# A change to a kernel

A Trainium2 kernel in Tile for eight cores. Each change is traced through the code before it is run; then its result is given, and at the end why.

## The inputs

From the reference program:

~~~python
kernel_name = 'mk_prb_d1_jaxref_r8_0d6f52'
_drawn_inputs = setup_float32
def setup_float32(seed: int=0):
    np.random.seed(seed)
    _w = jnp.asarray
    def _L0_attn_setup():
        import jax, jax.numpy as jnp
        import numpy as np
        DIM_IN, DIM_K, DIM_V, N_QUERY = (128, 128, 128, 8)
        def _kaiming_uniform(key, shape):
            fan_in = shape[-2] if len(shape) > 1 else shape[-1]
            gain = 1.0 / np.sqrt(3.0)
            bound = gain * np.sqrt(3.0 / fan_in)
            return jax.random.uniform(key, shape, jnp.float32, -bound, bound)
        key = jax.random.key(0)
        kx, kq, kk, kv, ko = jax.random.split(key, 5)
        x = jax.random.normal(kx, (4, 256, DIM_IN), dtype=jnp.float32)
        proj_q = _kaiming_uniform(kq, (N_QUERY, DIM_IN, DIM_K))
        proj_k = _kaiming_uniform(kk, (DIM_IN, DIM_K))
        proj_v = _kaiming_uniform(kv, (DIM_IN, DIM_V))
        proj_o = _kaiming_uniform(ko, (N_QUERY, DIM_IN, DIM_V))
        return {'x': x, 'proj_q': proj_q, 'proj_k': proj_k, 'proj_v': proj_v, 'proj_o': proj_o}
    _L0_attn_in = _L0_attn_setup()
    def _L0_ffn_setup():
        import jax, jax.numpy as jnp
        import numpy as np
        A, M, H = (4, 128, 128)
        E, N = (8, 512)
        key = jax.random.key(0)
        kx, k1, k2 = jax.random.split(key, 3)
        x = jax.random.normal(kx, (A, M, H), dtype=jnp.float32)
        w1 = jax.random.normal(k1, (E, H, N), dtype=jnp.float32) * 0.02
        w2 = jax.random.normal(k2, (E, N, H), dtype=jnp.float32) * 0.02
        return {'x': x, 'w1': w1, 'w2': w2}
    _L0_ffn_in = _L0_ffn_setup()
    _d = {'L0_attn_x': _L0_attn_in['x'], 'L0_attn_proj_q': _L0_attn_in['proj_q'], 'L0_attn_proj_k': _L0_attn_in['proj_k'], 'L0_attn_proj_v': _L0_attn_in['proj_v'], 'L0_attn_proj_o': _L0_attn_in['proj_o'], 'L0_ffn_w1': _L0_ffn_in['w1'], 'L0_ffn_w2': _L0_ffn_in['w2']}
    _x0 = _d['L0_attn_x']
    _d['L0_attn_x'] = jax.random.normal(jax.random.fold_in(jax.random.key(0), 1), (8, 1024, 128), dtype=_x0.dtype)
    del _x0
    return _d
def setup_float32(seed=0):
    import zlib
    import numpy as np
    out = dict(_drawn_inputs(seed))
    spreads = {}
    factors = {}
    for name, (base, spread) in spreads.items():
        noise = np.random.default_rng([zlib.crc32(name.encode()), seed]).standard_normal(out[name].shape)
        drawn = base * np.exp(spread * noise) if base else spread * noise
        out[name] = jnp.asarray(drawn.astype(out[name].dtype))
    for name, factor in factors.items():
        out[name] = (out[name] * factor).astype(out[name].dtype)
    return out
def setup_inputs():
    return {k: jnp.asarray(v).astype(jnp.bfloat16) for k, v in setup_float32(0).items()}
~~~

## The kernel

This version passes the check below.

~~~python
from contextlib import ExitStack
import concourse.bass as bass
from concourse import mybir
from concourse.libnrt import PhysicalAddress, get_dma_mask_from_physical, logical_to_physical_core_id
from concourse.masks import make_identity
BF = mybir.dt.bfloat16
F32 = mybir.dt.float32
ACT = mybir.ActivationFunctionType
ALU = mybir.AluOpType
ET = mybir.EngineType
CORES = ("core_a", "core_b", "hbm")
NH = 8
NB = 8
CB = 2
NC = 5
CQ = CB * 128
SHIFT = 65.0
LIMIT = 1.0
AX = mybir.AxisListType.X
GROUP = [list(range(8))]
def input_shard_spec():
    return {
        "L0_attn_x": (CORES, None, None),
        "L0_ffn_w1": (CORES, None, None),
        "L0_ffn_w2": (CORES, None, None),
    }
def kernel(tc, ins, outs):
    nc = tc.nc
    x = ins["L0_attn_x"][0].rearrange("(p j) d -> p j d", j=NB)
    wq, wk = ins["L0_attn_proj_q"], ins["L0_attn_proj_k"]
    wv, wo = ins["L0_attn_proj_v"], ins["L0_attn_proj_o"]
    w1, w2 = ins["L0_ffn_w1"][0], ins["L0_ffn_w2"][0]
    out = outs[0][:, :, :].rearrange("r (p j) d -> p r (j d)", j=NB)
    x_last = ins["L0_attn_x"][0].rearrange("(h i j) d -> i h j d", h=2, j=NB)
    out_last = outs[0][:, :, :].rearrange("r (h i j) d -> i r h (j d)", h=2, j=NB)
    with ExitStack() as ctx:
        const = ctx.enter_context(tc.sbuf_pool(name="const", bufs=1))
        ptp = ctx.enter_context(tc.sbuf_pool(name="ptp", bufs=5))
        small = ctx.enter_context(tc.sbuf_pool(name="small", bufs=4))
        ring = ctx.enter_context(tc.psum_pool(name="ring", bufs=1))
        def ctile(shape, dt, name):
            return const.tile(shape, dt, name=name)
        xt = ctile([128, NB, 128], BF, "xt")
        xr = ctile([128, 2, 128], BF, "xr")
        xl = ctile([128, 2, 128], BF, "xl")
        wk_t = ctile([128, 128], BF, "wk_t")
        wv_t = ctile([128, 128], BF, "wv_t")
        wo_t = ctile([128, 4, 2, 128], BF, "wo_t")
        wq_t = ctile([128, NH, 128], BF, "wq_t")
        w1_t = ctile([128, 512], BF, "w1_t")
        w2_t = ctile([128, 4, 128], BF, "w2_t")
        wor = wo[:, :, :].rearrange("(a two) d v -> a (two d) v", two=2).rearrange("a (p e) v -> p a e v", e=2)
        wqr = wq[:, :, :].rearrange("h d k -> d h k")
        nc.sync.dma_start(out=xt[:, 0:4], in_=x[:, 0:4])
        nc.scalar.dma_start(out=wv_t[:], in_=wv[:, :])
        nc.sync.dma_start(out=wo_t[:], in_=wor)
        nc.scalar.dma_start(out=xt[:, 4:8], in_=x[:, 4:8])
        nc.scalar.preload_act_table_set("natural_log_exp_and_others")
        nc.sync.dma_start(out=wk_t[:], in_=wk[:, :])
        nc.sync.dma_start(out=wq_t[:, 0:4], in_=wqr[:, 0:4])
        nc.sync.dma_start(out=wq_t[:, 4:8], in_=wqr[:, 4:8])
        for e in range(2):
            nc.gpsimd.dma_start(out=xr[64 * e:64 * e + 64], in_=x_last[:, :, 6 + e])
        nc.sync.dma_start(out=w1_t[:], in_=w1[:, :])
        nc.sync.dma_start(out=w2_t[:], in_=w2[:, :].rearrange("(c n) h -> n c h", n=128))
        warm = ctile([128, 512], BF, "warm")
        nc.vector.memset(warm[:], 0.0)
        eps_t = ctile([128, 1], F32, "eps_t")
        nc.vector.memset(eps_t[:], 1e-5)
        ident = ctile([128, 128], BF, "ident")
        make_identity(nc, ident[:])
        va = ctile([128, NB, NH, 130], BF, "va")
        nc.gpsimd.memset(va[:, :, :, 128:129], 1.0)
        ones = ctile([128, 1], BF, "ones")
        nc.vector.memset(ones[:], 1.0)
        mean_w = ctile([128, 1], BF, "mean_w")
        nc.vector.memset(mean_w[:], 1.0 / 128)
        xn = ctile([128, NB, 128], BF, "xn")
        xnT = ctile([128, NB, 128], BF, "xnT")
        xnTf = xnT[:].rearrange("p j t -> p (j t)")
        kT = ctile([128, NB, 128], BF, "kT")
        qT = ctile([128, NH, 1024], BF, "qT")
        sq = ctile([128, NH, 1024], BF, "sq")
        sqk = ctile([128, 1024], BF, "sqk")
        safe = ctile([128, 5], F32, "safe")
        good = ctile([128, 1], mybir.dt.int32, "good")
        xbar = ctile([128, 1], BF, "xbar")
        nkbar = ctile([128, 1], F32, "nkbar")
        yacc = ctile([128, NB, 128], F32, "yacc")
        yout = ctile([128, NB, 128], BF, "yout")
        every = ctile([128, 3, 8, CQ], BF, "every")
        every_last = ctile([64, 2, 8, CQ], BF, "every_last")
        woT = ctile([128, 1152], BF, "woT")
        bw = ctile([128, NH, 128], BF, "bw")
        ge = ctile([128, 128], BF, "ge")
        gall = ctile([128, 8, 128], BF, "gall")
        g_t = ctile([128, 128], BF, "g_t")
        def slot(dt=F32):
            turn[0] += 1
            tag = f"slot{turn[0] % 3}"
            return ring.tile([128, 1024], dt, name=tag, tag=tag)
        def acc_slot(dt=F32):
            turn[1] += 1
            tag = f"acc{turn[1] % 2}"
            return ring.tile([128, 512 if dt == F32 else 1024], dt, name=tag, tag=tag)
        turn = [0, 0]
        def flat(ap):
            return ap.rearrange("p a b -> p (a b)")
        cc = ctx.enter_context(tc.collective(replica_groups=GROUP, shared_outs=[gall[:], every[:], every_last[:]], sems=1 + NC))
        ctx.enter_context(tc.manual_schedule(engines={ET.PE, ET.Activation, ET.DVE, ET.SP, ET.Pool}))
        st = ctile([128, NB, 6], F32, "st")
        mv = ctile([128, NB, 2], F32, "mv")
        lnv = ctile([128, NB], F32, "lnv")
        rstd = ctile([128, NB], F32, "rstd")
        def stats(js):
            for j in js:
                nc.vector.bn_stats(st[:, j], xt[:, j])
        def aggr(js):
            for j in js:
                nc.vector.bn_aggr(mv[:, j], st[:, j])
        def deviation(js):
            sl = slice(js[0], js[-1] + 1)
            nc.scalar.activation(lnv[:, sl], mv[:, sl, 1], ACT.Ln, bias=eps_t[:])
            nc.scalar.activation(rstd[:, sl], lnv[:, sl], ACT.Exp, scale=-0.5)
        def apply(js, eng=None):
            for j in js:
                (eng or nc.vector).tensor_scalar(xn[:, j], xt[:, j], mv[:, j, 0:1], rstd[:, j:j + 1],
                                                 ALU.subtract, ALU.mult)
        def transposes(u, js, first=False):
            if first:
                xps[u] = acc_slot(BF)
            for j in js:
                i = j - 4 * u
                nc.tensor.transpose(xps[u][:, i * 128:(i + 1) * 128], xn[:, j], ident[:])
        def evac_transposes(u):
            nc.vector.tensor_copy(xnTf[:, u * 512:(u + 1) * 512], xps[u][:, 0:512])
        xps = {}
        def evac_to(eng, dst, src):
            if eng == "a":
                nc.scalar.copy(dst, src)
            else:
                nc.vector.tensor_copy(dst, src)
        def wo_transposes(u):
            ps = acc_slot(BF)
            if u == 0:
                nc.tensor.transpose(ps[:, 0:128], wv_t[:], ident[:])
            for i in range(4):
                nc.tensor.transpose(ps[:, 128 + i * 128:256 + i * 128], wo_t[:, 2 * u + i // 2, i % 2], ident[:])
            if u == 0:
                nc.scalar.copy(woT[:, 0:640], ps[:, 0:640])
            else:
                nc.scalar.copy(woT[:, 640:1152], ps[:, 128:640])
        def bw_half(u, ps):
            rhs = woT[:, 128 + u * 512:640 + u * 512].rearrange("v (a e p) -> v a p e", a=2, e=2)
            nc.tensor.matmul(ps[:, 0:512], woT[:, 0:128], rhs, start=True, stop=True)
            evac_to("v" if u else "a", flat(bw[:, 4 * u:4 * u + 4]), ps[:, 0:512])
        ps = slot()
        for i in range(7):
            nc.tensor.matmul(ps[:, 0:512], warm[:, 0:128], warm[:], start=True, stop=True)
        stats([0, 1])
        aggr([0, 1])
        deviation([0, 1])
        stats([2, 3])
        aggr([2, 3])
        deviation([2, 3])
        wo_transposes(0)
        wo_transposes(1)
        apply([1], nc.gpsimd)
        apply([0])
        kps = slot()
        nc.tensor.matmul(kps[:, 0:1], xn[:, 0], mean_w[:], start=True, stop=True)
        stats([4])
        apply([2, 3])
        nc.vector.tensor_copy(xbar[:], kps[:, 0:1])
        transposes(0, [0, 2, 3, 1], True)
        nc.tensor.matmul(kps[:, 1:2], wk_t[:], xbar[:], start=True, stop=True)
        stats([5, 6, 7])
        evac_transposes(0)
        nc.vector.tensor_scalar(nkbar[:], kps[:, 1:2], -1.0, None, ALU.mult)
        bw_half(0, slot())
        aggr([4, 5, 6, 7])
        deviation([4, 5, 6, 7])
        D = 3
        items = []
        def keys(u, ps, eng):
            nc.tensor.matmul(ps, wk_t[:], xnTf[:, u * 512:(u + 1) * 512], start=True, stop=True)
            if eng == "a":
                nc.scalar.activation(flat(kT[:, 4 * u:4 * u + 4]), ps, ACT.Identity, bias=nkbar[:])
            else:
                nc.vector.tensor_scalar(flat(kT[:, 4 * u:4 * u + 4]), ps, nkbar[:], None, ALU.add)
        def square(eng, dst, src):
            eng.tensor_tensor(dst, src, src, ALU.mult)
        def q_item(c, u, eng, sq_eng=None):
            def fill(ps):
                for i in range(4):
                    nc.tensor.matmul(ps[:, i * CQ:(i + 1) * CQ], wq_t[:, 4 * u + i],
                                     xnTf[:, c * CQ:(c + 1) * CQ] if c < 3 else
                                     flat(xl[:]),
                                     start=True, stop=True)
            def evac(ps):
                q = qT[:, 4 * u:4 * u + 4, c * CQ:(c + 1) * CQ]
                evac_to(eng, q, ps[:].rearrange("p (h q) -> p h q", h=4))
                if sq_eng:
                    square(sq_eng, sq[:, 4 * u:4 * u + 4, c * CQ:(c + 1) * CQ], q)
            items.append((fill, evac, None))
        def v_item(g, t, eng):
            def fill(ps):
                for i in range(4):
                    nc.tensor.matmul(ps[:, i * 256:(i + 1) * 256], xnT[:, 4 * t + i], flat(bw[:, 2 * g:2 * g + 2]),
                                     start=True, stop=True)
            def evac(ps):
                evac_to(eng, va[:, 4 * t:4 * t + 4, 2 * g:2 * g + 2, 0:128],
                        ps[:].rearrange("p (j h d) -> p j h d", j=4, h=2))
            items.append((fill, evac, None))
        def run(item):
            ps = slot()
            item[0](ps)
            item[1](ps)
        nm = ctile([128, 6], BF, "nm")
        nmax = ctile([128, 6], F32, "nmax")
        def norms(ps, col, blocks, at=0, start=True):
            groups = blocks if isinstance(blocks[0], list) else [blocks]
            spans = []
            for g in groups:
                for i, b in enumerate(g):
                    nc.tensor.matmul(ps[:, at + i:at + i + 1], b, ones[:], start=start, stop=True,
                                     skip_group_check=not start)
                spans.append((at, at + len(g)))
                at += len(g)
            for i, (lo, hi) in enumerate(spans):
                nc.vector.reduce_max(nm[:, col + i:col + i + 1], ps[:, lo:hi], axis=AX)
        def decide(ps, cols, at=0, start=True):
            n = len(cols)
            for i, c in enumerate(cols):
                nc.tensor.matmul(ps[:, at + i * 128:at + 128 + i * 128], nm[:, c:c + 1].to_broadcast([128, 128]),
                                 ident[:], start=start, stop=True, skip_group_check=not start)
            nc.vector.reduce_max(nmax[:, cols[0]:cols[-1] + 1],
                                 ps[:, at:at + n * 128].rearrange("p (k t) -> p k t", k=n), axis=AX)
        def verdict(k, q, key):
            nc.vector.tensor_scalar(safe[:, k:k + 1], nmax[:, q:q + 1], nmax[:, key:key + 1], LIMIT, ALU.mult, ALU.is_le)
        def q_squares(h0, h1, c):
            return [sq[:, h, q * 128:(q + 1) * 128] for h in range(h0, h1) for q in range(c * CB, (c + 1) * CB)]
        def larger_squares(c):
            cols = slice(c * CQ, (c + 1) * CQ)
            nc.vector.tensor_tensor(sq[:, 0:4, cols], sq[:, 0:4, cols], sq[:, 4:8, cols], ALU.max)
            nc.vector.tensor_tensor(sq[:, 0:2, cols], sq[:, 0:2, cols], sq[:, 2:4, cols], ALU.max)
        SPARE = CB * 129
        hooks = {}
        def bound_hooks(k, blocks, at, then):
            def last(acc):
                decide(acc, [k + 1], SPARE + 64, False)
                verdict(k, k + 1, 0)
            hooks[at] = lambda acc: norms(acc, k + 1, blocks, SPARE, False)
            hooks[then] = last
        accs = {}
        def blocks_of(c):
            return [2 * c, 2 * c + 1] if c < 3 else [c + 3]
        def s_item(h, c, s, pieces=1):
            state = {}
            blocks = blocks_of(c)
            w = 128 * len(blocks)
            kbs = range(s * 4, s * 4 + 4) if c < 3 else range(NB)
            def fill(ps):
                for i, kb in enumerate(kbs):
                    nc.tensor.matmul(ps[:, i * w:(i + 1) * w], kT[:, kb], qT[:, h, blocks[0] * 128:blocks[0] * 128 + w],
                                     start=True, stop=True)
            def evac(ps):
                state["pt"] = pt = ptp.tile([128, 1024], BF, name="pt", tag="pt")
                k = 4 if c > 1 else 3 if c else 2 if h >= 4 else s
                n = 1024 // pieces
                for i in range(pieces):
                    nc.scalar.activation(pt[:, i * n:(i + 1) * n], ps[:, i * n:(i + 1) * n], ACT.Exp, bias=-SHIFT,
                                         scale=1.0 if c > 2 or (c == 2 and h > D - 2) else safe[:, k:k + 1])
            def post():
                pt = state["pt"]
                if kbs[0] == 0:
                    accs[h, c] = slot() if (h, c) == (NH - 1, NC - 1) else acc_slot()
                acc = accs[h, c]
                for i, kb in enumerate(kbs):
                    for qb in range(len(blocks)):
                        nc.tensor.matmul(acc[:, qb * 129:(qb + 1) * 129], pt[:, i * w + qb * 128:i * w + (qb + 1) * 128],
                                         va[:, kb, h, 0:129], start=(kb == 0 and qb == 0),
                                         stop=(kb == NB - 1 and qb == len(blocks) - 1), skip_group_check=True)
                if (h, c, s) in hooks:
                    hooks[h, c, s](acc)
                if kbs[-1] == NB - 1:
                    finish(h, c)
            items.append((fill, evac, post))
        def ffn_fill(ps):
            for j in range(NB):
                nc.tensor.matmul(ps[:, j * 128:(j + 1) * 128], xnT[:, j] if j < 6 else xl[:, j - 6], g_t[:],
                                 start=True, stop=True)
        def ffn_item():
            def evac(ps):
                nc.vector.tensor_tensor(flat(yacc[:, 0:CB]), ps[:, 0:CQ], flat(yacc[:, 0:CB]), ALU.add)
                nc.vector.tensor_tensor(flat(yacc[:, CB:6]), ps[:, CQ:768], flat(xt[:, CB:6]), ALU.add)
                nc.vector.tensor_tensor(flat(yacc[:, 6:8]), ps[:, 768:1024], flat(xr[:]), ALU.add)
            items.append((ffn_fill, evac, None))
        def slow_path():
            kept = list(turn)
            turn[0] += 1
            turn[1] += 1
            ps = slot()
            ffn_fill(ps)
            nc.vector.tensor_tensor(flat(yacc[:, 0:6]), ps[:, 0:768], flat(xt[:, 0:6]), ALU.add)
            nc.vector.tensor_tensor(flat(yacc[:, 6:8]), ps[:, 768:1024], flat(xr[:]), ALU.add)
            m = ctile([128, 1], F32, "slow_m")
            r = ctile([128, 1], F32, "slow_r")
            pb = ctile([128, NB, 128], BF, "slow_p")
            pT = ctile([128, NB, 128], BF, "slow_pT")
            vh = ctile([128, NB, 130], BF, "slow_v")
            qh = ctile([128, 1024], BF, "slow_q")
            qb = ctile([128, 128], BF, "slow_qb")
            with tc.For_i(0, NH) as h:
                nc.vector.tensor_copy(vh[:, :, 0:129], va[:, :, bass.ds(h, 1), 0:129].rearrange("p k o d -> p k (o d)"))
                nc.vector.tensor_copy(qh[:], qT[:, bass.ds(h, 1), :].rearrange("p o q -> p (o q)"))
                with tc.For_i(0, NB) as b:
                    nc.vector.tensor_copy(qb[:], qh[:, bass.ds(b * 128, 128)])
                    turn[0] = kept[0] + 1
                    ps = slot()
                    for u in range(2):
                        nc.tensor.matmul(ps[:, u * 512:(u + 1) * 512], qb[:], flat(kT[:, 4 * u:4 * u + 4]),
                                         start=True, stop=True)
                    nc.vector.reduce_max(m[:], ps[:], axis=AX, negate=True)
                    nc.scalar.activation(flat(pb[:]), ps[:], ACT.Exp, bias=m[:])
                    pp = slot(BF)
                    for kb in range(NB):
                        nc.tensor.transpose(pp[:, kb * 128:(kb + 1) * 128], pb[:, kb], ident[:])
                    nc.vector.tensor_copy(flat(pT[:]), pp[:])
                    acc = acc_slot()
                    for kb in range(NB):
                        nc.tensor.matmul(acc[:, 0:129], pT[:, kb], vh[:, kb, 0:129],
                                         start=(kb == 0), stop=(kb == NB - 1))
                    nc.vector.reciprocal(r[:], acc[:, 128:129])
                    y = yacc[:, bass.ds(b, 1)].rearrange("p o d -> p (o d)")
                    nc.vector.scalar_tensor_tensor(y, acc[:, 0:128], r[:], y, ALU.mult, ALU.add)
            nc.vector.tensor_copy(yout[:, 0:2 * CB], yacc[:, 0:2 * CB])
            turn[:] = kept
            nc.gpsimd.memset(kT[:], 0.0)
            nc.gpsimd.memset(va[:, :, :, 0:128], 0.0)
        def finish(h, c):
            acc = accs.pop((h, c))
            blocks = blocks_of(c)
            n = len(blocks)
            rl = small.tile([128, CB], F32, name="rl", tag="rl")
            a = acc[:, 0:n * 129].rearrange("p (j d) -> p j d", j=n)
            nc.vector.reciprocal(rl[:, 0:n], a[:, :, 128])
            for i, b in enumerate(blocks):
                prev = xt[:, b] if c == 0 and h == 0 else yacc[:, b]
                nc.vector.scalar_tensor_tensor(yout[:, b] if h == NH - 1 else yacc[:, b],
                                               a[:, i, 0:128], rl[:, i:i + 1], prev, ALU.mult, ALU.add)
            if h == NH - 1 and c > 1:
                gather(c)
        def ffn_weights(ps):
            w1T = ctile([128, 4, 128], BF, "w1T")
            for c in range(4):
                nc.tensor.transpose(ps[:, c * 128:(c + 1) * 128], w1_t[:, c * 128:(c + 1) * 128], ident[:])
            nc.vector.tensor_copy(flat(w1T[:]), ps[:, 0:512])
            def second():
                ps = slot()
                for c in range(4):
                    nc.tensor.matmul(ps[:, 0:128], w1T[:, c], w2_t[:, c], start=(c == 0), stop=(c == 3))
                nc.vector.tensor_copy(ge[:], ps[:, 0:128])
                inc = cc.remote_dma_broadcast_einops(gall[:], ge[:], remote_sem=cc.sems[0], repeat="R p f -> S p R f")
                cc.wait_inc(cc.sems[0], inc, acquire=[gall[:]])
            def third():
                gs = ctile([128, 4, 128], F32, "gs")
                nc.gpsimd.tensor_tensor(gs[:], gall[:, 0:4], gall[:, 4:8], ALU.add)
                nc.gpsimd.tensor_tensor(gs[:, 0:2], gs[:, 0:2], gs[:, 2:4], ALU.add)
                nc.gpsimd.tensor_tensor(g_t[:], gs[:, 0], gs[:, 1], ALU.add)
            second.third = third
            return second
        def gather(c):
            cols = slice(c * CQ, (c + 1) * CQ)
            if c < 3:
                own = [(flat(yout[:, c * CB:(c + 1) * CB]), out[:, 0, cols], lambda r: every[:, c, r])]
                got, rest = every[:, c], out[:, 1:8, cols]
            else:
                last = slice(6 * 128, 8 * 128)
                got, rest = every_last[:, c - 3], out_last[:, 1:8, c - 3, last]
                own = []
                for e in range(2):
                    at = slice((6 + e) * 128, (7 + e) * 128)
                    own.append((yout[64 * e:64 * e + 64, c + 3], out_last[:, 0, c - 3, at],
                                lambda r, e=e: every_last[:, c - 3, r, e * 128:(e + 1) * 128]))
            for mine, place, _ in own:
                nc.sync.dma_start(out=place, in_=mine)
            for arm in tc.SwitchCoreId([ET.Pool, ET.SP], n=256):
                rank = arm.logical % 8
                phys = [logical_to_physical_core_id(arm.logical - rank + r, arm.node_id_4) for r in range(8)]
                root = [p for p in range(128) if physical(p, arm.node_id_4) == arm.logical - rank][0]
                masks = {}
                for r in range(1, 8):
                    p = [p for p in range(128) if physical(p, arm.node_id_4) == arm.logical - rank + r][0]
                    masks[r] = get_dma_mask_from_physical(p, root)
                if rank == 0:
                    total = sum(bin(m).count("1") for m in masks.values()) * len(own)
                    cc.wait_inc(cc.sems[1 + c], total, acquire=[got])
                    nc.sync.dma_start(out=rest, in_=got[:, 1:8])
                else:
                    pa = PhysicalAddress.from_phys(root, node_id=arm.node_id_4)
                    for mine, _, place in own:
                        cc.remote_dma(place(rank), mine, remote_sem=cc.sems[1 + c],
                                      pid=pa.pnc, routing_id=pa.rid, dma_engine_mask=masks[rank])
        def physical(p, node):
            from concourse.libnrt import physical_to_logical_core_id
            return physical_to_logical_core_id(p, node)
        def held(item):
            item()
            fill, evac, post = items.pop()
            ps = slot()
            fill(ps)
            return lambda: evac(ps), post
        keys(0, acc_slot()[:], "v")
        square(nc.gpsimd, sqk[:, 0:512], flat(kT[:, 0:4]))
        first_q, _ = held(lambda: q_item(0, 0, "a"))
        first_q()
        apply([4, 5, 6, 7])
        first_v, _ = held(lambda: v_item(0, 0, "a"))
        second_v, _ = held(lambda: v_item(1, 0, "a"))
        transposes(1, [4, 5, 6, 7], True)
        square(nc.vector, sq[:, 0:4, 0:CQ], qT[:, 0:4, 0:CQ])
        evac_transposes(1)
        first_v()
        second_v()
        s00, p00 = held(lambda: s_item(0, 0, 0))
        bps = acc_slot()
        norms(bps, 1, [[sqk[:, i * 128:(i + 1) * 128] for i in range(4)], q_squares(0, 4, 0)])
        keys(1, acc_slot()[:], "a")
        decide(bps, [1, 2], 128)
        verdict(0, 2, 1)
        third_v, _ = held(lambda: v_item(0, 1, "v"))
        s00()
        square(nc.gpsimd, sqk[:, 512:1024], flat(kT[:, 4:8]))
        s10, p10 = held(lambda: s_item(1, 0, 0))
        third_v()
        turn[1] += 1
        second = ffn_weights(acc_slot(BF))
        s10()
        s20, p20 = held(lambda: s_item(2, 0, 0))
        s20()
        turn[1] += 1
        norms(bps, 0, [sqk[:, 512 + i * 128:640 + i * 128] for i in range(4)], 64)
        p00()
        decide(bps, [0], 384)
        nc.vector.tensor_tensor(nmax[:, 0:1], nmax[:, 0:1], nmax[:, 1:2], ALU.max)
        verdict(1, 2, 0)
        s01, p01 = held(lambda: s_item(0, 0, 1))
        s01()
        p10()
        s11, p11 = held(lambda: s_item(1, 0, 1))
        s11()
        q4, _ = held(lambda: q_item(0, 1, "v", nc.gpsimd))
        q4()
        p01()
        v3, _ = held(lambda: v_item(1, 1, "a"))
        v3()
        p11()
        s21, p21 = held(lambda: s_item(2, 0, 1))
        s21()
        p20()
        items.append((None, None, p21))
        bound_hooks(2, q_squares(4, 8, 0), (2, 0, 1), (3, 0, 0))
        s_item(3, 0, 0)
        v_item(2, 0, "a")
        s_item(3, 0, 1)
        v_item(2, 1, "v")
        s_item(4, 0, 0)
        q_item(1, 0, "v", nc.gpsimd)
        s_item(4, 0, 1)
        q_item(1, 1, "v", nc.gpsimd)
        s_item(5, 0, 0)
        v_item(3, 0, "a")
        s_item(5, 0, 1)
        v_item(3, 1, "v")
        s_item(6, 0, 0)
        s_item(6, 0, 1)
        bound_hooks(3, q_squares(0, 2, 1), (6, 0, 0), (6, 0, 1))
        hooks[5, 0, 1] = lambda acc: larger_squares(1)
        s_item(7, 0, 0)
        ffn_item()
        s_item(7, 0, 1)
        nc.gpsimd.tensor_copy(xl[:].rearrange("p h (e i) -> p h e i", e=2),
                              xnT[:, 6:8].rearrange("p e (h i) -> p h e i", h=2))
        long_from = len(items)
        for h in range(NH):
            s_item(h, 1, 0)
            if h < 4:
                q_item(2 + h // 2, h % 2, "va"[h % 2], nc.gpsimd)
            s_item(h, 1, 1)
        bound_hooks(4, q_squares(0, 2, 2) + q_squares(0, 2, 3), (5, 1, 0), (6, 1, 0))
        hooks[3, 1, 0] = lambda acc: larger_squares(2)
        hooks[4, 1, 0] = lambda acc: larger_squares(3)
        more = hooks[6, 1, 0]
        def last_decision(acc):
            more(acc)
            nc.vector.tensor_reduce(safe[:, 4:5], safe[:], axis=AX, op=ALU.min)
            nc.vector.tensor_copy(good[:], safe[:, 4:5])
        hooks[6, 1, 0] = last_decision
        check_at = len(items) - 1 + D
        for h in range(NH):
            s_item(h, 2, 0)
            s_item(h, 2, 1)
        long_to = len(items)
        for c in (3, 4):
            for h in range(NH):
                s_item(h, c, 0, 2 if c == 4 and h == NH - 1 else 1)
        n = len(items)
        posted = 0
        for i in range(n + 2):
            if i < n and items[i][0]:
                fill, evac, _ = items[i]
                ps = slot()
                fill(ps)
                evac(ps)
            lag = 2 if i < long_from or i >= long_to else D
            while posted <= i - lag:
                if items[posted][2]:
                    items[posted][2]()
                posted += 1
            if i == check_at:
                ok = nc.values_load(good[0:1, 0:1], min_val=0, max_val=1)
                with tc.If(ok == 0, preferred_fallthrough_block=False):
                    slow_path()
                gather(0)
                gather(1)
            if i == 0:
                bw_half(1, slot())
            if i == 1:
                second()
            if i == 5:
                second.third()
~~~

## The check

Each version is built for the chip and then run in the instruction-level simulator with its race detector on. The run must end, and the outputs must be finite and agree with the reference within bounds. A version can fail by a data race, a semaphore race, a deadlock, NaN or inf, wrong values, a read of memory that it has not written, or a refusal by the build. The simulator fills memory that was never written with NaN and refuses most reads of bytes that still belong to an earlier tile. Tile gives a tile its slot at its first write; tiles of one tag take their slots in the order in which the code first writes them, while other ready work may be reordered; a deadlock over slots is found when the kernel is built. The race detector takes semaphore waits and drains, with what follows from them, as order. Queue order serves between TensorE's matmuls and transposes, except in the row-tile case below; on another engine it does not order a compute instruction's write after an earlier compute instruction's read, whatever the distance. It also counts as data races, when nothing orders them, two engines on one PSUM bank and 32-partition quadrant, reads included; two matmuls from different row tiles of one tiling mode into one bank and quadrant; and two Pool instructions in which different Q7 cores both read or both write the same 16 partitions, the cores being counted from each operand's start partition. A wait on an engine's compute instruction covers its earlier compute instructions. Most reads of SBUF or PSUM bytes last written under another tensor's name are refused, padding included.

## Change 1, to the kernel above

~~~diff
--- before.py
+++ after.py
@@ -15,7 +15,7 @@
 NC = 5
 CQ = CB * 128
 SHIFT = 65.0
-LIMIT = 1.0
+LIMIT = 125.0 ** 2
 AX = mybir.AxisListType.X
 GROUP = [list(range(8))]
 def input_shard_spec():
@@ -465,6 +465,7 @@
         v_item(2, 0, "a")
         s_item(3, 0, 1)
         v_item(2, 1, "v")
+        long_from = len(items)
         s_item(4, 0, 0)
         q_item(1, 0, "v", nc.gpsimd)
         s_item(4, 0, 1)
@@ -474,15 +475,14 @@
         s_item(5, 0, 1)
         v_item(3, 1, "v")
         s_item(6, 0, 0)
+        ffn_item()
         s_item(6, 0, 1)
         bound_hooks(3, q_squares(0, 2, 1), (6, 0, 0), (6, 0, 1))
         hooks[5, 0, 1] = lambda acc: larger_squares(1)
         s_item(7, 0, 0)
-        ffn_item()
         s_item(7, 0, 1)
         nc.gpsimd.tensor_copy(xl[:].rearrange("p h (e i) -> p h e i", e=2),
                               xnT[:, 6:8].rearrange("p e (h i) -> p h e i", h=2))
-        long_from = len(items)
         for h in range(NH):
             s_item(h, 1, 0)
             if h < 4:
~~~

### Trace

1. The hunks, in order.
 - `LIMIT = 125.0 ** 2`: alters the scalar that `verdict` compares against, so it touches `safe` columns 0..4, `good` and the `tc.If` branch.
 - `long_from = len(items)` now stands before `s_item(4, 0, 0)`: alters the lag of posts in the item loop, so it touches `ptp` buffers, acc tags and hook timing.
 - `ffn_item()` moves between `s_item(6, 0, 0)` and `s_item(6, 0, 1)`: renumbers items and touches a `slot` tag, `yacc`, `xl` and `g_t`.
 - The old `long_from` line is removed.

2. LIMIT. `verdict` forms `nmax[q]*nmax[key] <= LIMIT`, where both are largest squared norms. Weights lie within ±1/sqrt(128), so an entry of q or k has variance about 128/384 = 1/3 and a squared norm is near 43. A maximum around 80 gives a product near 6400, below 15625. The verdicts become 1, `good` becomes 1 and the slow path is skipped. Does the fast path stay finite? A product within the limit bounds scores by 125, so the exponent is at most 60. Typical scores have deviation near 4, so exponents lie around -45 to -85, inside normal fp32 and bf16 range. Nothing fails there.

3. Item numbers after the change. `held` pops what it appends, so the list begins with p21 at 0. Then s300 1, v20 2, s301 3, v21 4; `long_from` = 5. Next s400 5, q10 6, s401 7, q11 8, s500 9, v30 10, s501 11, v31 12, s600 13, ffn 14, s601 15, s700 16, s701 17, s(0,1,0) 18, q_item(2,0) 19, s(0,1,1) 20. In the passing version s601 was 14, s700 15, ffn 16 and `long_from` 18.

4. Do five `pt` buffers suffice at lag 3? At trip i the evac of i comes before post(i-3), so at most items i-3..i are live: four. The tag has `bufs=5`, so it fits.

5. Is ffn at 14 early for its inputs? `second()` runs at i=1 and `second.third()` at i=5, so `g_t` is written. `xl` is copied before the loop. `yacc[:, 0:CB]` is first written by `finish(0, 0)` in `p01`, before the loop. These reads are covered.

6. Hook for column 2. `hooks[2,0,1]` runs with post 0 at i=2, and `hooks[3,0,0]` with post 1 at i=3, which writes `safe[:, 2:3]`. Its first reader is s400's evac at i=5. Both posts precede `long_from`, so the column is written in time.

7. Hook for column 3. `bound_hooks(3, q_squares(0, 2, 1), (6, 0, 0), (6, 0, 1))` places `verdict(3, 4, 0)` in the post of s601. The reader is any c == 1 item: `k = 4 if c > 1 else 3 if c else ...`, so `scale=safe[:, 3:4]`. The first is item 18. Which comes first?
 - In the loop, `fill(ps)` and `evac(ps)` of item i come before `while posted <= i - lag`.
 - At i=17 the lag is 3, so posts reach 14.
 - At i=18 evac(18) emits the Exp reading `safe[:, 3:4]`, and only then does post 15 (s601) run `last(acc)` and write that column.
 - In the passing version s601 was item 14, its lag was 2, and its post ran at i=16, two trips before the read.

8. Does anything else write that column first? `safe` is a `ctile` with no memset; only `verdict` and the final minimum into column 4 write it. Columns 0, 1 and 2 are written earlier, so the tile has its slot, but the four bytes per partition of column 3 are untouched. Tile derives dependencies from the written order of accesses, so the later write becomes a write after the read, not a producer for it. The Exp therefore reads never-written bytes on every schedule.

9. Other hooks. `larger_squares(1)` runs with post 11 at i=14, after q11's squares at item 8; the norms run with post 13 at i=16. Column 4's hooks sit within c == 1 items, where lag 3 already applied, and keep their distances. Those orders hold.

10. Weighing. The one certain fault is the scale operand of s(0,1,0), read one post before its verdict is written. The simulator's fill there is NaN, which would spread into `pt`, the accumulator and `yacc`; the earliest event is the read of unwritten memory itself. The forecast is a failure by that read, with NaN as the neighbouring description.

Verdict before the run: it reads memory that it has not written, or goes out of bounds (chance of passing: 4 in 100).

### Result

The version read memory that it had not written, or went out of bounds.

~~~text
concourse.bass_interp.WorkerFailure: Worker process crashed during simulation: 1 (exit code 1), 2 (exit code 1), 3 (exit code 1), 4 (exit code 1), 5 (exit code 1), 6 (exit code 1), 7 (exit code 1), 8 (exit code 1)
Worker 1 raised RuntimeError: Attempt to read data for sbuf tensor safe_148 (id: 27) accessed memory that's uninitialized
(The other workers' errors are in this exception's `raised`, and on stderr.)
~~~

## Trying a fix

Steps 7 and 8 found it: the message's `safe_148` is the tile `safe`, whose column 3 item 18 reads at i=18 before post 15 writes it. The repair must finish that verdict by i=17; moving the three hooks one `s_item` earlier keeps both the new lag and the ffn position.

~~~diff
--- before.py
+++ after.py
@@ -478,6 +478,6 @@
         ffn_item()
         s_item(6, 0, 1)
-        bound_hooks(3, q_squares(0, 2, 1), (6, 0, 0), (6, 0, 1))
-        hooks[5, 0, 1] = lambda acc: larger_squares(1)
+        bound_hooks(3, q_squares(0, 2, 1), (5, 0, 1), (6, 0, 0))
+        hooks[5, 0, 0] = lambda acc: larger_squares(1)
         s_item(7, 0, 0)
         s_item(7, 0, 1)
~~~

Posts 9, 11 and 13 now run at i=12, 14 and 16: `larger_squares(1)` follows item 8's squares, and the verdict precedes the read at i=18. No key is shared and columns 258 to 449 fit the bank. `decide` follows the start matmul of head 6, so its bits are clear. The main remaining risk is the fast path's numbers, which the old LIMIT likely never exposed; the norm estimate makes a pass likely. Chance of passing: 88 in 100.

The patched version passed the check.

The run confirms that the patched version passes, limit, lag and `ffn_item()` position kept; it was not run on a chip. It cures the fault: the verdict comes before its first use. It gives up two trips between item 8's squares and `larger_squares(1)`, now i = 12 instead of 14. By the code, the verdicts of columns 2 and 4 already precede their readers. The pass does not show separately that the fast path was taken.

## Why change 1 failed

Rule, from the message and the check's terms: most reads of uninitialised bytes are refused, a scale operand's as here, and since dependencies follow the written order, a write later in the code is no producer for such a read. Before the change, lag 2 and the earlier item number kept the verdict two trips ahead of the Exp.

By the code, a chip would also be harmed (not run): the scores would be scaled by whatever bytes column 3 held.

The trace in hindsight. The forecast was right, and by the real cause. Steps 7 and 8 decide it, and both hold. The message confirms an uninitialised read of the tensor of step 8, without naming the column. The patched version passed with the new limit, the new `long_from` and the moved `ffn_item()`, so it is consistent with the closures of steps 2, 4 and 5. Step 2 is inexact in calling both factors largest squared norms: for columns 3 and 4, `larger_squares` first takes the elementwise maximum of squares over four heads, so the query factor is an upper bound on the squared norms and can be larger than the step's estimate. A product within the limit still bounds the scores.

To carry over. When a software-pipelined item list gets a longer post lag or reordered items, recompute for each hook the trip at which its post runs, and compare it with the trip of the first evac that reads the hook's result, including the order of evac and posts inside one trip.
